# A change to a kernel

A Trainium2 kernel in raw Bass. Each change is traced through the code before it is run; then its result is given, and at the end why.

## The inputs

From the reference program:

~~~python
kernel_name = 'mk_adaln_attn_ffn_d1_seqx_r4_317c47'
~~~

The reference program's inputs, by name, type and shape:

~~~text
x: float32 [16, 256, 256]
cond_1024: float32 [16, 256]
L0_cond_w_q: float32 [256, 256]
L0_cond_b_q: float32 [256]
L0_cond_w_k: float32 [256, 256]
L0_cond_b_k: float32 [256]
L0_cond_w_v: float32 [256, 256]
L0_cond_b_v: float32 [256]
L0_cond_w_o: float32 [256, 256]
L0_cond_b_o: float32 [256]
L0_cond_w_f1: float32 [256, 1024]
L0_cond_b_f1: float32 [1024]
L0_cond_w_f2: float32 [1024, 256]
L0_cond_b_f2: float32 [256]
L0_cond_w_ada: float32 [256, 1536]
L0_cond_b_ada: float32 [1536]
L0_attn_wq: float32 [256, 256]
L0_attn_wk: float32 [256, 256]
L0_attn_wv: float32 [256, 256]
L0_attn_wgq: float32 [256, 128]
L0_attn_wgk: float32 [256, 128]
L0_attn_wgv: float32 [256, 128]
L0_attn_r_out_w: float32 [128, 256]
L0_attn_gate_local_w: float32 [16, 16]
L0_attn_gate_remote_w: float32 [16, 16]
L0_attn_w_out: float32 [256, 256]
L0_cond2_weight: float32 [256, 256]
L0_ffn_Wg: float32 [4, 256]
L0_ffn_bg: float32 [4]
L0_ffn_Wi: float32 [1024, 256]
L0_ffn_Wo: float32 [256, 1024]
L0_ffn_A: float32 [4, 4, 256]
L0_ffn_B: float32 [4, 1024, 4]
~~~

## The kernel

This version passes the check below. Parts that the changes do not touch are left out, as marked.

~~~python
import math
from contextlib import ExitStack
import numpy as np
import concourse.bass as bass
from concourse import mybir
F32 = mybir.dt.float32
F32R = mybir.dt.float32r
BF16 = mybir.dt.bfloat16
I32 = mybir.dt.int32
ALU = mybir.AluOpType
ACT = mybir.ActivationFunctionType
AX = mybir.AxisListType
NB, S, D, FF = 16, 256, 256, 1024
NT = 2 * NB
EPS = 1e-7
TMAX = float(np.float32(1.0 - 1e-5))
CL = math.atanh(TMAX)
def _beta(a, b):
    return math.exp(math.lgamma(a) + math.lgamma(b) - math.lgamma(a + b))
RT = _beta(8, 0.5) / _beta(128, 0.5)
class Meter:
    def __init__(self, fixed, each):
        self.fixed, self.each = fixed, each
# ... lines 24 to 30 stand in the diff
        return self.time(o)
    def tensor_copy(self, o, i):
        return self.time(o)
    def memset(self, o, v):
        return self.time(o)
    def reciprocal(self, o, i):
        return self.time(o)
    def scalar_tensor_tensor(self, out, **k):
        return self.time(out)
    def tensor_tensor_reduce(self, out, **k):
        return self.time(out)
    def tensor_reduce(self, o, i, *a, **k):
        return self.time(i)
    def bn_stats(self, o, i):
        return self.time(i)
    def bn_aggr(self, o, i):
        return self.time(i)
class Lane:
    done, latest = {}, 0
    def __init__(self, nc, ctx, name, usual=100, limit=16000):
        self.free, self.usual = 0, usual
        self.nc, self.ctx, self.name, self.limit = nc, ctx, name, limit
# ... lines 53 to 59 stand in the diff
        Lane.latest = max(Lane.latest, self.free)
        token = None
        if mark:
            if self.count >= self.limit:
                self.sem = self.ctx.enter_context(self.nc.semaphore(f"s_{self.name}{self.turn}"))
                self.turn += 1
                self.count = 0
            self.count += 1
            token = (self.sem, self.count)
# ... lines 69 to 74 stand in the diff
    def play(self, eng):
        seen = {}
        for fn, after, token in self.ops:
            for sem, value in after:
                if seen.get(sem.name, 0) < value:
                    seen[sem.name] = value
                    eng.wait_ge(sem, value)
            ins = fn(eng)
            if token is not None:
                ins.then_inc(token[0], 16 if token[1] == 16 and "d_" in token[0].name else 1)
# ... lines 85 to 90 left out
class Ring:
    def __init__(self, tiles):
        self.tiles, self.free = tiles, [(None, i) for i in range(len(tiles))]
    def take(self):
        assert self.free, "no tile is free"
        self.free.sort(key=lambda f: max([Lane.done.get((t[0].name, t[1]), 0) for t in flat(f[0])] + [0]))
        over, i = self.free.pop(0)
        return self.tiles[i], over, i
    def give(self, i, *over):
        self.free.append((flat(over), i))
def grab(ring):
    while not ring.free:
        yield None
    when = min(max([Lane.done.get((t[0].name, t[1]), 0) for t in flat(f[0])] + [0]) for f in ring.free)
    yield when - 100
    while not ring.free:
        yield None
    return ring.take()
def weave(*threads):
    start = max([0] + [Lane.latest])
    live = [[start, i, g, False] for i, g in enumerate(threads)]
    idle = 0
    while live:
        live.sort(key=lambda x: x[:2])
        s = live[0]
        Lane.latest = 0
        try:
            hint = next(s[2])
        except StopIteration:
            live.pop(0)
            idle = 0
            continue
        if Lane.latest:
            s[0], s[3], idle = Lane.latest, False, 0
        elif isinstance(hint, (int, float)) and hint > s[0]:
            s[0], s[3] = hint, False
        elif isinstance(hint, (int, float)):
            idle = 0
        else:
            idle += 1
            assert idle < 50 * len(live), "the stages wait for each other"
            s[3] = True
            s[0] = max(s[0], min([x[0] for x in live if not x[3]] or [s[0]])) + 1
def program(nc, A, out, nb=NB, taps=None):
    ctx = ExitStack()
    with ctx:
# ... lines 137 to 143 stand in the diff
        def load(name, dst, src, lane=sp, *after):
            sem = ctx.enter_context(nc.semaphore(f"d_{name}"))
            loads[name] = lane.dma(lambda e: e.dma_start(dst, src), sem, 16, *after)
            return loads[name]
        G = Ring([ctx.enter_context(nc.psum_tensor(f"pG{i}", [128, 512], F32)) for i in range(8)])
        X = sb("X", [128, NT, D])
        X1 = X
        GR = sb("GR", [128, 1536])
        XR = [sb(f"XR{i}", [128, 2, D]) for i in range(2)]
        ident = sb("ident", [128, 128])
        identb = sb("identb", [128, 128], BF16)
        identr = sb("identr", [128, 128])
        maskb = sb("maskb", [128, 320 + 320 + 128 + 256], BF16)
        zsel = sb("zsel", [128, 24])
        zselr = sb("zselr", [128, 24])
        hsel = sb("hsel", [128, 2])
        condT = sb("condT", [128, 2, 16])
# ... lines 161 to 163 left out
        b2 = sb("b2", [128, D])
        b1w2 = sb("b1w2", [128, 258])
        W12 = sb("W12", [128, 2, 256])
        GG = sb("GG", [128, 2, 258])
        wat = sb("wat", [128, 2, 928])
        wgkv = sb("wgkv", [128, 2, 256])
        wr = sb("wr", [128, D])
        wout = sb("wout", [128, 2, D])
        w2c = sb("w2c", [128, 2, D])
        dT = sb("dT", [128, 2, 16])
        ysT = sb("ysT", [128, 2, 16])
        WiT = sb("WiT", [128, 2, FF])
        WoT = sb("WoT", [128, 8, D])
        wrt = sb("wrt", [128, 2, 20])
        bg = sb("bg", [128, 4])
        ltm = sb("ltm", [128, 16])
        Bst = sb("Bst", [128, FF])
        mv = sb("mv", [128, NT, 2])
        bn = sb("bn", [128, 4, 6])
        rX, ssX, rX1, ssX1 = (sb(n, [128, NT]) for n in ("rX", "ssX", "rX1", "ssX1"))
        lp = sb("lp", [128, 10, NT])
        FR = sb("FR", [128, 8192])
        FA = sb("FA", [128, 10752])
        RND = sb("RND", [128, 2048])
        frp, fap = [0], [0]
        FW = sb("FW", [128, 3072])
        SQ = sb("SQ", [128, 2, 768])
        fwp = [0]
        def cut(arena, ptr, *shape):
            n = int(np.prod(shape))
            a = arena[:, ptr[0]:ptr[0] + n]
            ptr[0] += n
            assert ptr[0] <= arena.shape[1], (ptr, arena.shape)
            names = "abcdef"[:len(shape)]
            if len(shape) == 1:
                return a
            kw = {names[i]: shape[i] for i in range(1, len(shape))}
            return a.rearrange(f"p ({' '.join(names)}) -> p {' '.join(names)}", **kw)
# ... lines 202 to 204 left out
        def chain(lane, fns, *after):
            tok = after
            for fn in fns:
                tok = lane.put(fn, tok)
                yield
        def size(ap):
            return int(np.prod(ap.shape[1:]))
        def thread(fn, name, before, *free):
            for b in range(nb):
                if before:
                    yield from need(before, b)
                for kind, lag in free:
                    yield from need(kind, b - lag)
                yield from fn(b)
                T[name, b] = True
        def need(kind, b):
            while b >= 0 and (kind, b) not in T:
                yield
        def ts(o, i, s1, s2, op0, op1=None):
            if op1 is None:
                return lambda e: e.tensor_scalar(o, i, s1, None, op0)
            return lambda e: e.tensor_scalar(o, i, s1, s2, op0, op1)
        def tt(o, a, b, op):
            return lambda e: e.tensor_tensor(o, a, b, op)
        def stt(o, a, s, b, op0, op1):
            return lambda e: e.scalar_tensor_tensor(out=o, in0=a, scalar=s, in1=b, op0=op0, op1=op1)
        def red(o, i, op=ALU.add, negate=False):
            return lambda e: e.tensor_reduce(o, i, AX.X, op, negate=negate)
        def rsqrt(x, y, a, b):
            fns = [ts(a.bitcast(I32), x.bitcast(I32), 1, None, ALU.logical_shift_right),
                   ts(y.bitcast(I32), a.bitcast(I32), -1.0, float(0x5F3759DF), ALU.mult, ALU.add)]
            for _ in range(3):
                fns += [tt(a, y, y, ALU.mult), stt(b, a, -0.5, x, ALU.mult, ALU.mult),
                        stt(y, b, 1.5, y, ALU.add, ALU.mult)]
            return fns
        def mm(o, lhsT, rhs, start, stop, *after, mark=False):
            passes = 4 if rhs.dtype == F32 else 1
            cost = max(passes * size(rhs), 128 * passes) / 2.4 / (4 if lhsT.shape[-1] == 32 else 1)
            return pe.put(lambda e: e.matmul(o, lhsT, rhs, start=start, stop=stop, skip_group_check=True),
                          *after, mark=mark, cost=cost)
        def tr(o, i, *after, mark=False):
            return pe.put(lambda e: e.transpose(o, i, ident[:, :]), *after, mark=mark)
        def acopy(o, i, *after):
            return act.put(lambda e: e.activation(o, i, ACT.Copy), *after)
        turn = [0]
        def evac(o, i, *after):
            turn[0] += 1
            if turn[0] % 3 == 0:
                return dve.put(lambda e: e.tensor_copy(o, i), *after)
            return acopy(o, i, *after)
        wqkv, bqkv, wo, bo = (cut(FW, fwp, *n) for n in ((2, 768), (768,), (2, D), (D,)))
# ... lines 256 to 301 stand in the diff
                tt(a, mean, mean, ALU.mult), tt(a, a, var, ALU.add),
                ts(ss, a, 256.0, 0.0, ALU.mult, ALU.add), ts(z, ss, EPS * EPS, None, ALU.max)], *after)
            yield from chain(dve, rsqrt(z, y, a, b), dve_last())
            yield from chain(dve, [tt(t, z, y, ALU.mult), ts(t, t, TMAX, None, ALU.min),
                                   ts(q, t, -1.0, 1.0, ALU.mult, ALU.add)], dve_last())
            yield from chain(dve, [lambda e: e.reciprocal(b, q), stt(q, t, 1.0, b, ALU.add, ALU.mult)], dve_last())
            tok = act.put(lambda e: e.activation(p, q, ACT.Ln), dve_last())
            yield from chain(dve, [
                tt(z, t, t, ALU.mult), ts(a, z, 1.0 / 11, None, ALU.mult),
                stt(a, a, 1.0 / 9, z, ALU.add, ALU.mult), stt(a, a, 1.0 / 7, z, ALU.add, ALU.mult),
                stt(a, a, 1.0 / 5, z, ALU.add, ALU.mult), stt(a, a, 1.0 / 3, z, ALU.add, ALU.mult),
                stt(a, a, 1.0, t, ALU.add, ALU.mult), ts(m, t, 0.25, None, ALU.is_lt),
                stt(a, p, -0.5, a, ALU.mult, ALU.add), tt(a, a, m, ALU.mult),
                stt(a, p, 0.5, a, ALU.mult, ALU.add), tt(q, a, y, ALU.mult),
                tt(a, q, q, ALU.mult), tt(a, a, var, ALU.mult), ts(z, a, 1e-6, None, ALU.add)], dve_last(), tok)
            yield from chain(dve, rsqrt(z, y, a, b), dve_last())
            yield from chain(dve, [tt(r, q, y, ALU.mult)], dve_last())
        def dve_last():
            return (dve.sem, dve.count)
        def act_last():
            return (act.sem, act.count)
# ... lines 323 to 346 stand in the diff
        bank, over, gi = G.take()
        for j in range(12):
            for c in range(2):
                t1 = mm(bank[:, 16 * j:16 * j + 16], wada[:, c, 128 * j:128 * j + 128], condT[:, c, :], c == 0, c == 1,
                        P_("wada"), P_("cond"), mark=j == 11 and c == 1)
        for j in range(12):
            o, i = adaT[:, j, :], bank[:, 16 * j:16 * j + 16]
            if j in (2, 3, 8, 9):
                t2 = dve.put(ts(o, i, badaT[:, j:j + 1], 1.0, ALU.add, ALU.add), t1, P_("bada"))
            else:
                t2 = dve.put(ts(o, i, badaT[:, j:j + 1], None, ALU.add), t1, P_("bada"))
        G.give(gi, t2)
        bank, over, gi = G.take()
        wg2 = wada.rearrange("p c (s k n) -> p c s k n", s=2, k=3)[:, :, :, 2, :]
        for c in range(2):
            t1 = mm(bank[0:16, :].rearrange("p (s n) -> p s n", s=2), condT[:, c, :], wg2[:, c], c == 0, c == 1, over,
# ... lines 363 to 370 stand in the diff
                bank, over, gi = G.take()
                for f in range(8):
                    t1 = mm(bank[:, 0:n], w1T[:, f, 128 * ic:128 * ic + 128], w[:, f, 0:n], f == 0, f == 7, over,
                            P_("w1T"), P_("w2"), consts, mark=f == 7)
                t2 = evac(dst[:, ic, :], bank[:, 0:n], t1)
                G.give(gi, t2)
                T["w12", ic, n] = t2
        bank, over, gi = G.take()
        for f in range(8):
            t1 = mm(bank[:, 0:256], b1c[:, f:f + 1].broadcast_to([128, 128]), w2x[:, f, :], f == 0, f == 7, over)
        for f in range(8):
            t1 = mm(bank[:, 256:258], b1c[:, f:f + 1].broadcast_to([128, 128]), w1T[:, f, 256:258], f == 0, f == 7,
# ... lines 383 to 416 stand in the diff
            return finish_up(nc, ctx, (pe, act, dve, pool, sp), loads, taps, dict(X1=X1, adaT=adaT, W12=W12, GG=GG, dT=dT, b1w2=b1w2, rX=rX), setup_done)
        frp[0], fap[0] = 0, 0
        QsT = [cut(FR, frp, 8, 256) for _ in range(2)]
        KsT = [cut(FR, frp, 8, 256) for _ in range(2)]
        PT = Ring([cut(FA, fap, 512) for _ in range(8)])
        tT = cut(FA, fap, 2, 256)
        mTs = [cut(FA, fap, 2, 256), XR[0]]
        HL = RND[:, :].rearrange("p (g h a d) -> p g h a d", g=2, h=16, a=4)
        Vg = [cut(FA, fap, 2, 16, 32) for _ in range(2)]
        U = [cut(FA, fap, 768) for _ in range(2)] + [SQ[:, 1, :]]
        OT = cut(FA, fap, 4, 256)
        O = cut(FA, fap, 2, 256)
        xn = cut(FA, fap, 2, 256)
        JK = sb("JK", [128, 2, 256])
        Z = sb("Z", [128, 2, 256])
        UOs = [sb(f"UO{i}", [128, 2, 256]) for i in range(2)]
        sm = sb("sm", [128, 64, 2])
# ... lines 434 to 439 left out
        ph1 = [setup_done, T["vg", 1], [P_(k) for k in ("wqkv", "bqkv", "wo", "bo")]]
        def s_mod(b, src, mean, r, sh, base, mT, so, lag, *after):
            for t in range(2):
                i = 2 * b + t
                tk = dve.put(ts(xn[:, t, :], src[:, i, :], mean[:, i:i + 1], r[:, i:i + 1], ALU.subtract, ALU.mult), *after, T.get(("xnT", base, b - 1)))
                yield
            bank, over, gi = yield from grab(G)
            for t in range(2):
                for c in range(2):
                    tp = tr(bank[:, 256 * c + 128 * t:256 * c + 128 * t + 128], xn[:, t, 128 * c:128 * c + 128], over, tk,
                            mark=t + c == 2)
            T["xnT", base, b] = tp
            yield
            for c in range(2):
                tk = act.put(lambda e, c=c, bank=bank: e.activation(mT[:, c, :], bank[:, 256 * c:256 * c + 256], ACT.Identity,
                                                         bias=adaT[:, sh + c, b:b + 1], scale=adaT[:, sh + 2 + c, b:b + 1]),
                             tp, T.get(("mTread", base, b - lag)))
                yield
            G.give(gi, tk)
            T["mT", base, b] = tk
            bank, over, gi = yield from grab(G)
            for t in range(2):
                for c in range(2):
                    tp = tr(bank[:, 256 * t + 128 * c:256 * t + 128 * c + 128], mT[:, c, 128 * t:128 * t + 128], over, tk,
                            mark=t + c == 2)
            for t in range(2):
                tk = act.put(lambda e, t=t, bank=bank: e.activation(JK[:, t, :], bank[:, 256 * t:256 * t + 256], ACT.Square,
                                                         accum_out=sm[:, so, t:t + 1]), tp, T.get(("sm0", base, b - lag)),
                             T.get(("jk",)))
                T["jk",] = tk
                yield
            T["mss", base, b] = tk
            T["mbank"] = (bank, gi, tk, tp)
# ... lines 473 to 479 stand in the diff
            yield from chain(dve, [ts(z, sm[:, so, :], EPS * EPS, None, ALU.max)] + rsqrt(z, y, a, c_)
                             + [ts(y, y, CL, 1.0, ALU.mult, ALU.min)], T["mss", 1, b], T.get(("Uw", b - 2)))
            T["sm0", 1, b] = dve_last()
        def s_qkv(b):
            so, mT, s1 = 32 * (b % 2), mTs[b % 2], T["sm0", 1, b]
            h_b = (h_b0, h_b1)[b % 2]
            yield from need("K", b - 2)
            for t in range(2):
                while 2 * b + t >= 3 and ("Uread", 2 * b + t - 3) not in T:
# ... lines 489 to 496 left out
                for c in range(2):
                    t1 = mm(b1[:, 0:256], mT[:, c, 128 * t:128 * t + 128], wqkv[:, c, 512:768], c == 0, c == 1, o1,
# ... lines 499 to 608 left out
        def s_out(b):
# ... lines 610 to 661 left out
            for t in range(2):
                tu = dve.put(stt(UOs[b % 2][:, t, :], bank[:, 256 * t:256 * t + 256], sm[:, 7, t:t + 1], bo[:, :], ALU.mult, ALU.add),
# ... lines 664 to 667 left out
        def s_fin(b):
            yield from finish(b, 0, X, ssX, X1, UOs[b % 2], T["UO", b])
            for t in range(2):
                i = 2 * b + t
                t1 = dve.put(lambda e, i=i, t=t: e.bn_stats(bn[:, t, :], X1[:, i, :]), T["x1", b, t], T.get(("bn", t)))
# ... lines 673 to 675 left out
        def finish(b, half, src, ssx, dst, UO, tu):
            bank, over, gi = yield from grab(G)
            tp = mm(bank[:, 0:256], ident[0:16, b:b + 1].broadcast_to([16, 128]), grow[:, 256 * half:256 * half + 256],
                    True, True, over, T["grow"], mark=True)
            yield
            for t in range(2):
                tz = dve.put(tt(Z[:, t, :], UO[:, t, :], bank[:, 0:256], ALU.mult), tp, tu, T.get(("Zread",)))
                yield
            G.give(gi, tz)
            r0 = 10 + 0
            s = lambda i: sm[:, r0 + i, :]
            for t in range(2):
# ... lines 688 to 696 stand in the diff
                tx = dve.put(lambda e, t=t, i=i, JD=JD: e.tensor_tensor_reduce(out=JD[:, :], in0=src[:, i, :], in1=Z[:, t, :],
                                                                        scale=1.0, scalar=0.0, op0=ALU.mult, op1=ALU.add,
                                                                        accum_out=sm[:, r0 + 2, t:t + 1]), tz, dve_last())
                yield
            T["UOread", b] = ta
            x2 = ssx[:, 2 * b:2 * b + 2]
            nn = sm[:, r0:r0 + 2, :]
            yy = sm[:, r0 + 3:r0 + 5, :]
            aa = sm[:, r0 + 5:r0 + 7, :]
            bb = sm[:, r0 + 7:r0 + 9, :]
            zz = sm[:, r0 + 9:r0 + 11, :]
            so, nz, th, psi = s(11), s(12), s(13), s(14)
# ... lines 709 to 714 left out
            yield from chain(dve, [lambda e: e.reciprocal(psi, nz), tt(psi, psi, so, ALU.mult),
                                   tt(psi, psi, th, ALU.mult), tt(y2, psi, psi, ALU.mult), tt(y2, y2, s(1), ALU.mult),
                                   tt(xy, psi, s(2), ALU.mult), ts(xy, xy, 2.0, 1.0, ALU.mult, ALU.add),
                                   tt(Aa, xy, y2, ALU.add), tt(den, x2, y2, ALU.mult), tt(den, den, xy, ALU.add),
                                   ts(den, den, EPS, None, ALU.max), lambda e: e.reciprocal(cb, den),
                                   tt(ca, Aa, cb, ALU.mult), tt(cb, cb, psi, ALU.mult),
                                   ts(den, x2, -1.0, 1.0, ALU.mult, ALU.add), tt(cb, cb, den, ALU.mult)], tw, dve_last())
            tc = dve_last()
            for t in range(2):
                i = 2 * b + t
                o = dst[:, i, :]
                t1 = dve.put(ts(o, src[:, i, :], sm[:, r0 + 19, t:t + 1], None, ALU.mult), tc, T.get(("dstfree",)))
                yield
# ... lines 728 to 740 stand in the diff
        G.free = [(flat([f[0], ph2]), f[1]) for f in G.free]
        if taps is not None and taps.get("stop") == 1:
            return finish_up(nc, ctx, (pe, act, dve, pool, sp), loads, taps, dict(X1=X1), ph2)
        fap[0], frp[0], fwp[0] = 0, 0, 0
        QsT = [cut(FR, frp, 8, 256) for _ in range(2)]
        KsT = [cut(FR, frp, 8, 256) for _ in range(2)]
        GQsT = GR[:, 0:1024].rearrange("p (a n) -> p a n", a=4)
        GKsT = GR[:, 1024:1536].rearrange("p (a n) -> p a n", a=4)
        NMT = sb("NMT", [128, 256])
        PT = Ring([cut(FA, fap, 512) for _ in range(8)])
        PT.free = [(ph2, i) for i in range(8)]
# ... lines 752 to 756 left out
        OO = cut(FA, fap, 2, 256)
        xsT = cut(FA, fap, 2, 256)
        zT = cut(FA, fap, 2, 256)
        h0p = cut(FA, fap, 2, 128)
        UG = cut(FA, fap, 2, 258)
        RL = JK2[:, 0, :].rearrange("p (t n) -> p t n", t=2)
        rT = JK2[:, 1, :]
        xn = SQ[:, 0, 0:512].rearrange("p (t n) -> p t n", t=2)
        mT = SQ[:, 1, 0:512].rearrange("p (t n) -> p t n", t=2)
        R2 = cut(FW, fwp, 4, 512)
# ... lines 767 to 773 stand in the diff
        LTW = sb("LTW", [128, 512])
        LT = LTW[:, 0:256]
        LW = LTW[:, 256:512].rearrange("p (t s a d) -> p t s a d", t=2, s=2, a=4)
        MO = [0, 320, 640, 768]
        for v in range(2):
            pool.put(lambda e, m=Vg[v]: e.memset(m, 0.0), ph2)
            a_ = pool.put(lambda e, v=v: e.memset(GV[v], 0.0), ph2)
        pool.put(lambda e: e.memset(h0p, 0.0), ph2)
        pool.put(lambda e: e.memset(nmhl, 0.0), ph2)
# ... lines 783 to 785 left out
        init2 = [ph2, pool_last(), [P_(k) for k in ("wr", "wout", "w2c", "wrt", "bg", "ltm", "wat", "wgkv", "b2")]]
# ... lines 787 to 790 left out
        def maskmm(o, off, n, rep, over):
            rhs = maskb[:, off:off + n]
            if rep > 1:
                rhs = rhs.unsqueeze(1).broadcast_to([128, rep, n])
                o = o.rearrange("p (r n) -> p r n", r=rep)
            return mm(o, identb[:, :], rhs, True, False, over, init2)
        def f32r(a):
# ... lines 798 to 804 stand in the diff
                for c in range(2):
                    tp = mm(bank[:, 0:258], mT[:, c, 128 * t:128 * t + 128], GG[:, c, :], c == 0, c == 1, over,
                            T["mT", 2, b], mark=c == 1)
                tu = acopy(UG[:, t, :], bank[:, 0:258], tp, T.get(("UGread", b - 1)))
                G.give(gi, tu)
                yield
                tq = dve.put(lambda e, t=t, mb=mb: e.tensor_tensor_reduce(
                    out=JD[:, :], in0=mb[:, 256 * t:256 * t + 256], in1=UG[:, t, 0:256], scale=1.0, scalar=0.0,
                    op0=ALU.mult, op1=ALU.add, accum_out=sm[:, 1, t:t + 1]), tu, tk, dve_last())
# ... lines 814 to 816 left out
            yield from chain(dve, [ts(z, sm[:, 0, :], EPS * EPS, None, ALU.max)] + rsqrt(z, y, a, c_)
                             + [ts(y, y, CL, 1.0, ALU.mult, ALU.min), tt(q, sm[:, 1, :], y, ALU.mult),
                                stt(q, UG[:, :, 256], 2.0, q, ALU.mult, ALU.add), tt(q, q, y, ALU.mult),
                                ts(q, q, b1w2[:, 256:257], EPS * EPS, ALU.add, ALU.max)]
                             + rsqrt(q, z, a, c_)
                             + [ts(z, z, CL, 1.0, ALU.mult, ALU.min), tt(k, z, y, ALU.mult)], T["mss", 2, b], tq)
            ck = T["sm0", 2, b] = T["UGread", b] = dve_last()
            bank, over, gi = yield from grab(G)
            for t in range(2):
                for c in range(2):
                    tp = mm(bank[:, 256 * t:256 * t + 256], mT[:, c, 128 * t:128 * t + 128], W12[:, c, :], c == 0, c == 1,
# ... lines 828 to 833 stand in the diff
                yield
                tu = dve.put(stt(UO[:, t, :], bank[:, 256 * t:256 * t + 256], sm[:, 7, t:t + 1], UO[:, t, :],
# ... lines 836 to 842 stand in the diff
            hlturn[0] += 1
            hl = HLs[v][:, 0:n]
            hi, lo = hilo(hl, kind)
            sv = src.rearrange("p (h d) -> p h d", d=16).unsqueeze(2).broadcast_to([128, n, 2, 16])
            th = acopy(hi, sv, ready, T.get(("hlread", v)))
            yield
            tl = dve.put(tt(lo, sv, hl[:, :, 0, :].unsqueeze(2).broadcast_to([128, n, 2, 16]), ALU.subtract), th)
            yield
            return hl, v, tl
        def b_proj(b):
# ... lines 853 to 1045 left out
        def b_mix(b):
# ... lines 1047 to 1049 left out
            sem = ctx.enter_context(nc.semaphore(f"d_xr{b}"))
            T["xr", b] = sp.dma(lambda e: e.dma_start(XR[b % 2][:, :, :], xv[:, 2 * b:2 * b + 2, :]), sem, 16,
# ... lines 1052 to 1120 left out
        def b_moe(b):
# ... lines 1122 to 1203 left out
            for hf in range(4):
                R = R2[:, hf, :]
# ... lines 1206 to 1215 left out
                for j in range(2):
                    f0 = 256 * hf + 128 * j
                    tp = mm(ps[:, 256 * j:256 * j + 256], f32r(Bst[64:128, f0:f0 + 128]), f32r(LT[64:128, :]), False,
                            True, ta, mark=j == 1)
                yield
                R4 = R.rearrange("p (j n) -> p j n", j=2)
                t2 = dve.put(tt(R4, R4, rhoT[:, :].unsqueeze(1).broadcast_to([128, 2, 256]), ALU.mult), ta, tb)
# ... lines 1223 to 1237 left out
            for t in range(2):
                tx = dve.put(stt(xr[:, t, :], ob[:, 256 * t:256 * t + 256], w12[:, t, 0:1], xr[:, t, :], ALU.mult, ALU.add),
                             tp, tx, tq)
                yield
            G.give(og, tx)
            T["zread",] = tp
            T["rwread",] = tx
            sem = ctx.enter_context(nc.semaphore(f"d_out{b}"))
            T["out", b] = sp.dma(lambda e, xr=xr: e.dma_start(
# ... lines 1247 to 1254 stand in the diff
    pe, act, dve, pool, sp = lanes
    n = 0
    for name, ap in taps["out"]:
        sem = ctx.enter_context(nc.semaphore(f"d_tap{name}"))
        src = bufs[name]
        n += 1
        tok = sp.dma(lambda e, ap=ap, src=src: e.dma_start(ap, src[:]), sem, 16, done)
        sp.ops.append((lambda e: e.nop(), flat(tok), None))
    run_lanes(nc, ctx, lanes)
def run_lanes(nc, ctx, lanes):
    pe, act, dve, pool, sp = lanes
    block = ctx.enter_context(nc.Block())
    @block.tensor
    def _(e):
        pe.play(e)
    @block.scalar
    def _(e):
        act.play(e)
    @block.vector
    def _(e):
        dve.play(e)
    @block.gpsimd
    def _(e):
        pool.play(e)
    @block.sync
    def _(e):
# ... lines 1281 to 1302 left out
    zsel = np.zeros((128, 24), np.float32)
# ... lines 1304 to 1308 left out
    ltm = np.array([[1.0 if j < i else 0.0 for j in range(4)] for i in range(4)], np.float32).reshape(16)
# ... lines 1310 to 1339 left out
~~~

## The check

Each version is built for the chip and then run in the instruction-level simulator with its race detector on. The run must end, and the outputs must be finite and agree with the reference within bounds. A version can fail by a data race, a semaphore race, a deadlock, NaN or inf, wrong values, a read of memory that it has not written, or a refusal by the build. The simulator fills memory that was never written with NaN and refuses most reads of bytes that still belong to an earlier tile.

## Change 1, to the kernel above

~~~diff
--- before.py
+++ after.py
@@ -24,7 +24,7 @@
     def time(self, ap, more=0):
         return self.fixed + more + self.each * int(np.prod(ap.shape[1:]))
     def activation(self, o, i, func, bias=0.0, scale=1.0, accum_out=None):
-        return self.time(o, 100 * (not isinstance(scale, float)) + 100 * (accum_out is not None))
+        return self.time(o, 90 * (not isinstance(scale, float)) + 135 * (accum_out is not None))
     def tensor_scalar(self, o, *a):
         return self.time(o)
     def tensor_tensor(self, o, *a):
@@ -53,7 +53,7 @@
         self.ops, self.count, self.turn = [], limit, 0
     def put(self, fn, *after, mark=True, cost=None):
         after = flat(after)
-        start = max([self.free] + [Lane.done.get((s.name, v), 0) + 110 for s, v in after])
+        start = max([self.free] + [Lane.done.get((s.name, v), 0) + self.notice(s) for s, v in after])
         if cost is None:
             cost = self.usual if isinstance(self.usual, int) else fn(self.usual)
         self.free = start + cost
@@ -69,6 +69,13 @@
             Lane.done[self.sem.name, self.count] = self.free
         self.ops.append((fn, after, token))
         return token
+    def notice(self, sem):
+        src = sem.name.split("_")[1][:3]
+        if src.startswith("pe"):
+            return 197
+        if self.name == "pe":
+            return 240
+        return 34 if src == "act" == self.name else 152 if src == "act" else 128
     def dma(self, fn, sem, value, *after):
         self.ops.append((fn, flat(after), (sem, 16)))
         return (sem, value)
@@ -137,7 +144,7 @@
         def sb(name, shape, dt=F32):
             return ctx.enter_context(nc.sbuf_tensor(name, shape, dt))
         pe, act, dve, pool, sp = (
-            Lane(nc, ctx, *n) for n in (("pe", 215), ("act", Meter(190, 0.83)),
+            Lane(nc, ctx, *n) for n in (("pe", 107), ("act", Meter(53, 0.83)),
                                       ("dve", Meter(60, 1.04)), ("pool", Meter(100, 2.4)), ("sp", 0)))
         Lane.done, Lane.latest = {}, 0
         loads = {}
@@ -256,46 +263,49 @@
         xv = A["x"].rearrange("b (t p) d -> p (b t) d", p=128)
         load("cond", condT[:, :, :], A["condT"].rearrange("(c p) b -> p c b", p=128))
         load("ident", ident[:, :], A["ident"])
-        for q in range(4):
-            load(f"x{q}", X[:, 8 * q:8 * q + 8, :], xv[:, 8 * q:8 * q + 8, :], act if q % 2 else sp)
         wada = cut(FA, [0], 2, 1536)
         w1T = cut(FA, [3584], 8, 258)
         w2x = cut(FA, [3584 + 2064], 8, 256)
         b1c = cut(FA, [3584 + 2048 + 2064], 8)
-        gate = cut(FA, [3584 + 2048 + 2064 + 16], 2, 256)
-        mf = cut(FA, [3584 + 2048 + 2064 + 16 + 512], 1024)
-        gtmp = cut(FA, [3584 + 2048 + 2064 + 16 + 512 + 1024], 2, 2, 256)
-        Bf = cut(FA, [1024], 1024)
-        Bh = cut(FA, [0], 1024)
-        w2sq = cut(FA, [3072], 2, 256)
         brow = SQ[0:16, 0, 0:512]
+        early = [WiT.rearrange("p c n -> p (c n)"), WoT.rearrange("p c n -> p (c n)")]
+        mf, Bf, Bh = early[0][:, 0:1024], early[0][:, 1024:2048], early[0][:, 0:1024]
+        gate = cut(early[1], [0], 2, 256)
+        gtmp = cut(early[1], [512], 2, 2, 256)
+        w2sq = cut(early[1], [1536], 2, 256)
+        def load_x(q, lane):
+            load(f"x{q}", X[:, 8 * q:8 * q + 8, :], xv[:, 8 * q:8 * q + 8, :], lane)
+        load_x(0, act)
         load("wada", wada, A["w_ada"].rearrange("(c p) n -> p c n", p=128))
         load("bada", badaT[:, :], A["badaT"])
+        load("b1c", b1c, A["b1c"], act)
+        load("w1T", w1T[:, :, 0:256], A["w1T"].rearrange("(c p) n -> p c n", p=128))
+        load("w2", w2x, A["w2"].rearrange("(c p) n -> p c n", p=128), act)
         load("brow0", brow[:, 0:256], A["b_ada"][512:768].partition_broadcast(16))
         load("brow1", brow[:, 256:512], A["b_ada"][1280:1536].partition_broadcast(16))
         load("wqkv", wqkv, A["wqkv"].rearrange("(c p) n -> p c n", p=128))
-        load("bqkv", bqkv[:, :], A["bqkv"].partition_broadcast(128))
-        load("w1T", w1T[:, :, 0:256], A["w1T"].rearrange("(c p) n -> p c n", p=128))
-        load("w2", w2x, A["w2"].rearrange("(c p) n -> p c n", p=128), act)
-        load("b1c", b1c, A["b1c"], act)
+        load("bqkv", bqkv[:, :], A["bqkv"].partition_broadcast(128), act)
         load("wo", wo, A["w_o"].rearrange("(c p) n -> p c n", p=128))
-        load("bo", bo[:, :], A["b_o"].partition_broadcast(128))
+        load("bo", bo[:, :], A["b_o"].partition_broadcast(128), act)
+        load_x(1, sp)
+        load_x(2, act)
+        load_x(3, sp)
         load("mf", mf, A["masks"], act)
-        load("zsel", zsel[:, :], A["zsel"], act)
-        load("hsel", hsel[:, :], A["hsel"], act)
-        load("ltm", ltm[:, :], A["ltm"].partition_broadcast(128), act)
-        load("b2", b2[:, :], A["b_f2"].partition_broadcast(128), act)
         load("wat", wat[:, :, 0:896], A["wat"].rearrange("(c p) n -> p c n", p=128))
+        load("zsel", zsel[:, :], A["zsel"])
+        load("hsel", hsel[:, :], A["hsel"])
+        load("gate0", gate[:, 0, :], A["gl"].partition_broadcast(128))
+        load("gate1", gate[:, 1, :], A["gr"].partition_broadcast(128))
+        load("w2c", w2c[:, :, :], A["weight"].rearrange("(c p) n -> p c n", p=128))
+        for r in range(8):
+            load(f"B{r}", Bf[16 * r:16 * r + 16, :], A["Bc"])
         load("wgkv", wgkv[:, :, :], A["wgkv"].rearrange("(c p) n -> p c n", p=128))
-        load("gate0", gate[:, 0, :], A["gl"].partition_broadcast(128), act)
-        load("gate1", gate[:, 1, :], A["gr"].partition_broadcast(128), act)
+        load("ltm", ltm[:, :], A["ltm"].partition_broadcast(128))
+        load("b2", b2[:, :], A["b_f2"].partition_broadcast(128))
         load("wr", wr[:, :], A["r_out_w"])
         load("wout", wout[:, :, :], A["w_out"].rearrange("(c p) n -> p c n", p=128))
-        load("w2c", w2c[:, :, :], A["weight"].rearrange("(c p) n -> p c n", p=128), act)
-        load("wrt", wrt[:, :, :], A["wrt"].rearrange("(c p) n -> p c n", p=128), act)
-        load("bg", bg[:, :], A["bg"].partition_broadcast(128), act)
-        load("WiT", WiT[:, :, :], A["WiT"].rearrange("(c p) n -> p c n", p=128))
-        load("WoT", WoT[:, :, :], A["WoT"].rearrange("(c p) n -> p c n", p=128))
+        load("wrt", wrt[:, :, :], A["wrt"].rearrange("(c p) n -> p c n", p=128))
+        load("bg", bg[:, :], A["bg"].partition_broadcast(128))
         def ln_prep(mean, var, ss, r, n, *after):
             a, b, y, t, z, p, q, m = (lp[:, i, 0:n] for i in range(8))
             yield from chain(dve, [
@@ -323,24 +333,23 @@
         def pool_last():
             return (pool.sem, pool.count)
         T = {}
-        for q in range(4):
-            for i in range(8 * q, 8 * q + 8):
-                if i >= 2 * nb:
-                    continue
+        NN = 2 * nb
+        def prep(i0, i1, mv_, ss, r, *after):
+            yield from ln_prep(mv_[:, i0:i1, 0], mv_[:, i0:i1, 1], ss[:, i0:i1], r[:, i0:i1], i1 - i0, *after)
+        def stats(i0, i1):
+            for i in range(i0, i1):
                 k = i % 4
-                t1 = dve.put(lambda e, i=i, k=k: e.bn_stats(bn[:, k, :], X[:, i, :]), loads[f"x{q}"], T.get(("bn", k)))
+                t1 = dve.put(lambda e, i=i, k=k: e.bn_stats(bn[:, k, :], X[:, i, :]), loads[f"x{i // 8}"], T.get(("bn", k)))
                 T["bn", k] = dve.put(lambda e, i=i, k=k: e.bn_aggr(mv[:, i, :], bn[:, k, :]), t1)
-        NN = 2 * nb
-        for _ in ln_prep(mv[:, 0:NN, 0], mv[:, 0:NN, 1], ssX[:, 0:NN], rX[:, 0:NN], NN, T["bn", (NN - 1) % 4]):
+                yield
+            yield from prep(i0, i1, mv, ssX, rX, T["bn", (i1 - 1) % 4])
+        FIRST = min(8, NN)
+        for _ in stats(0, FIRST):
             pass
-        nmean = dve_last()
         def P_(t):
             return loads[t]
         tb = pool.put(lambda e: e.tensor_copy(identb[:, :], ident[:, :]), P_("ident"))
         pool.put(lambda e: e.tensor_copy(identr[:, :].bitcast(F32R), ident[:, :]), P_("ident"))
-        tb = pool.put(lambda e: e.tensor_copy(maskb[:, :], mf), P_("mf"))
-        pool.put(lambda e: e.tensor_copy(zselr[:, :].bitcast(F32R), zsel[:, :]), P_("zsel"))
-        pool.put(lambda e: e.tensor_scalar(wgkv[:, :, :], wgkv[:, :, :], 0.25, None, ALU.mult), P_("wgkv"))
         t1 = pool.put(lambda e: e.memset(w1T[:, :, 257:258], 0.0))
         tb = pool.put(lambda e: e.tensor_copy(w1T[:, :, 256:257], b1c.unsqueeze(2)), P_("b1c"))
         consts = pool_last()
@@ -363,8 +372,6 @@
                     mark=c == 1)
         T["grow"] = dve.put(tt(grow[:, :], bank[0:16, :], brow[:, :], ALU.add), t1, P_("brow0"), P_("brow1"))
         wada_read = t1
-        for r in range(8):
-            load(f"B{r}", Bf[16 * r:16 * r + 16, :], A["Bc"], sp, wada_read)
         G.give(gi, T["grow"])
         for ic in range(2):
             for dst, w, n in ((W12, w2x, 256), (GG, w1T, 258)):
@@ -383,34 +390,7 @@
                     mark=f == 7)
         T["b1w2"] = evac(b1w2[:, :], bank[:, 0:258], t1)
         G.give(gi, T["b1w2"])
-        for g in range(2):
-            t1 = pool.put(lambda e, g=g: e.tensor_tensor(gtmp[:, g], wat[:, :, 0:256],
-                                                         gate[:, g, :].unsqueeze(1).broadcast_to([128, 2, 256]), ALU.mult),
-                          P_("wat"), P_(f"gate{g}"))
-            for c in range(2):
-                T["wgate"] = dve.put(red(wat[:, c, 896 + 16 * g:912 + 16 * g],
-                                         gtmp[:, g, c].rearrange("p (h d) -> p h d", d=16)), t1)
-        t1 = dve.put(ts(ysT[:, :, :], condT[:, :, :], 1.0 / 16, None, ALU.mult), P_("cond"))
-        yq = lp[:, 8, 0:32].rearrange("p (c b) -> p c b", c=2)
-        t2 = dve.put(tt(yq, ysT[:, :, :], ysT[:, :, :], ALU.mult), t1)
-        t3 = pool.put(lambda e: e.tensor_tensor(w2sq, w2c[:, :, :], w2c[:, :, :], ALU.mult), P_("w2c"))
-        bank, over, gi = G.take()
-        for oc in range(2):
-            for c in range(2):
-                t1 = mm(bank[:, 16 * oc:16 * oc + 16], w2sq[:, c, 128 * oc:128 * oc + 128], yq[:, c, :], c == 0, c == 1,
-                        over, t2, t3, mark=True)
-        dz, dy, da, db = (lp[:, i, 0:32] for i in (9, 0, 1, 2))
-        for _ in chain(dve, [ts(dz, bank[:, 0:32], 1e-8, None, ALU.add)], t1, dve_last()):
-            pass
-        G.give(gi, dve_last())
-        for _ in chain(dve, rsqrt(dz, dy, da, db), dve_last()):
-            pass
-        T["dT"] = dve.put(lambda e: e.tensor_copy(dT[:, :, :], dy.rearrange("p (c b) -> p c b", c=2)), dve_last())
-        t1 = dve.put(lambda e: e.tensor_copy(Bh[:, :].bitcast(F32R), Bf[:, :]), [P_(f"B{r}") for r in range(8)], wada_read)
-        t2 = dve.put(tt(Bf[:, :], Bf[:, :], Bh[:, :], ALU.subtract), t1)
-        t3 = dve.put(ts(Bf[:, :], Bf[:, :], hsel[:, 1:2], None, ALU.mult), t2, P_("hsel"))
-        T["Bst"] = dve.put(stt(Bst[:, :].bitcast(F32R), Bh[:, :], hsel[:, 0:1], Bf[:, :], ALU.mult, ALU.add), t3)
-        setup_done = [dve_last(), act_last(), pool_last(), T["b1w2"], T["Bst"],
+        setup_done = [dve_last(), act_last(), pool_last(), T["b1w2"],
                       pe.put(lambda e: e.matmul(bank[0:2, 100:102], ident[:, 0:2], ident[:, 0:2], start=True, stop=True),
                              dve_last(), P_("ident"))]
         if taps is not None and taps.get("stop") == 0:
@@ -473,7 +453,9 @@
         def s_norm(b):
             so = 32 * (b % 2)
             yield from need("Q", b - 2)
-            yield from s_mod(b, X, mv[:, :, 0], rX, 0, 1, mTs[b % 2], so, 2, ph1)
+            while b > 3 and ("prep",) not in T:
+                yield
+            yield from s_mod(b, X, mv[:, :, 0], rX, 0, 1, mTs[b % 2], so, 2, ph1, T["prep",] if b > 3 else None)
             bank, gi, tk, tp = T["mbank"]
             G.give(gi, tk)
             z, y, a, c_ = (sm[:, so + i, :] for i in (1, 2, 3, 4))
@@ -688,9 +670,10 @@
                 ta = act.put(lambda e, t=t: e.activation(JK[:, t, :], UO[:, t, :], ACT.Square,
                                                          accum_out=sm[:, r0, t:t + 1]), tu, T.get(("finsm",)),
                              T.get(("jk",)))
+                T["jk",] = ta
                 yield
                 ta = act.put(lambda e, t=t: e.activation(JK[:, t, :], Z[:, t, :], ACT.Square,
-                                                         accum_out=sm[:, r0 + 1, t:t + 1]), tz, ta)
+                                                         accum_out=sm[:, r0 + 1, t:t + 1]), tz, T["jk",])
                 T["jk",] = ta
                 yield
                 i = 2 * b + t
@@ -728,13 +711,58 @@
                 T["x1", b, t] = dve.put(stt(o, Z[:, t, :], sm[:, r0 + 20, t:t + 1], o, ALU.mult, ALU.add), t1)
                 yield
             T["Zread",] = T["finsm",] = T["x1", b, 1]
+        def s_late():
+            yield from need("Q", 0)
+            if NN > FIRST:
+                yield from stats(FIRST, NN)
+            T["prep",] = dve_last()
+            yield from need("Q", min(3, nb - 1))
+            T["maskb"] = pool.put(lambda e: e.tensor_copy(maskb[:, :], mf), P_("mf"))
+            pool.put(lambda e: e.tensor_copy(zselr[:, :].bitcast(F32R), zsel[:, :]), P_("zsel"))
+            pool.put(lambda e: e.tensor_scalar(wgkv[:, :, :], wgkv[:, :, :], 0.25, None, ALU.mult), P_("wgkv"))
+            yield
+            for g in range(2):
+                t1 = pool.put(lambda e, g=g: e.tensor_tensor(gtmp[:, g], wat[:, :, 0:256],
+                                                             gate[:, g, :].unsqueeze(1).broadcast_to([128, 2, 256]), ALU.mult),
+                              P_("wat"), P_(f"gate{g}"))
+                for c in range(2):
+                    T["wgate"] = dve.put(red(wat[:, c, 896 + 16 * g:912 + 16 * g],
+                                             gtmp[:, g, c].rearrange("p (h d) -> p h d", d=16)), t1)
+            t1 = dve.put(ts(ysT[:, :, :], condT[:, :, :], 1.0 / 16, None, ALU.mult), P_("cond"))
+            yq = lp[:, 8, 0:32].rearrange("p (c b) -> p c b", c=2)
+            t2 = dve.put(tt(yq, ysT[:, :, :], ysT[:, :, :], ALU.mult), t1)
+            t3 = pool.put(lambda e: e.tensor_tensor(w2sq, w2c[:, :, :], w2c[:, :, :], ALU.mult), P_("w2c"))
+            bank, over, gi = yield from grab(G)
+            for oc in range(2):
+                for c in range(2):
+                    t1 = mm(bank[:, 16 * oc:16 * oc + 16], w2sq[:, c, 128 * oc:128 * oc + 128], yq[:, c, :], c == 0, c == 1,
+                            over, t2, t3, mark=True)
+            T["w2sq"] = t1
+            dz, dy, da, db = (lp[:, i, 0:32] for i in (9, 0, 1, 2))
+            yield from chain(dve, [ts(dz, bank[:, 0:32], 1e-8, None, ALU.add)], t1, dve_last())
+            G.give(gi, dve_last())
+            yield from chain(dve, rsqrt(dz, dy, da, db), dve_last())
+            T["dT"] = dve.put(lambda e: e.tensor_copy(dT[:, :, :], dy.rearrange("p (c b) -> p c b", c=2)), dve_last())
+            t1 = dve.put(lambda e: e.tensor_copy(Bh[:, :].bitcast(F32R), Bf[:, :]), [P_(f"B{r}") for r in range(8)], T["maskb"])
+            t2 = dve.put(tt(Bf[:, :], Bf[:, :], Bh[:, :], ALU.subtract), t1)
+            t3 = dve.put(ts(Bf[:, :], Bf[:, :], hsel[:, 1:2], None, ALU.mult), t2, P_("hsel"))
+            T["Bst"] = dve.put(stt(Bst[:, :].bitcast(F32R), Bh[:, :], hsel[:, 0:1], Bf[:, :], ALU.mult, ALU.add), t3)
+            yield
+            used = [dve_last(), pool_last(), T["w2sq"]]
+            load("WiT", WiT[:, :, :], A["WiT"].rearrange("(c p) n -> p c n", p=128), sp, used)
+            load("WoT", WoT[:, :, :], A["WoT"].rearrange("(c p) n -> p c n", p=128), sp, used)
+            if nb > 10:
+                yield from need("Y", 9)
+                yield from prep(0, 20, mv2, ssX1, rX1, dve_last())
         JK2 = sb("JK2", [128, 2, 256])
         JD = XR[1][:, 0, :]
         mv2 = sb("mv2", [128, NT, 2])
         weave(thread(s_norm, "N", None), thread(s_qkv, "Q", "N"), thread(s_heads, "K", "Q"), thread(s_att, "A", "K"),
-              thread(s_out, "O", "A"), thread(s_fin, "Y", "O"))
-        for _ in ln_prep(mv2[:, 0:NN, 0], mv2[:, 0:NN, 1], ssX1[:, 0:NN], rX1[:, 0:NN], NN, dve_last()):
-            pass
+              thread(s_out, "O", "A"), thread(s_fin, "Y", "O"), s_late())
+        HALF = 20 if nb > 10 else 0
+        if not HALF:
+            for _ in prep(0, NN, mv2, ssX1, rX1, dve_last()):
+                pass
         pe_end = pe.put(lambda e: e.matmul(bank[0:2, 100:102], ident[:, 0:2], ident[:, 0:2], start=True, stop=True),
                         dve_last(), [f[0] for f in G.free if f[0]])
         ph2 = [pe_end, dve_last(), act_last(), pool_last()]
@@ -767,7 +795,7 @@
         rhoT = cut(FW, fwp, 256)
         h0T = cut(FW, fwp, 2, 256)
         JD = cut(FW, fwp, 256)
-        nm = lp[:, 0:2, 0:24]
+        nm = SQ[:, 1, 512:560].rearrange("p (t n) -> p t n", t=2)
         nmhl = hall[:, 0:256].rearrange("p (t r n) -> p t r n", t=2, r=2)
         gt = [hall[:, 256 + 64 * i:320 + 64 * i].rearrange("p (t n) -> p t n", t=2) for i in range(2)]
         RW = SQ[:, 0, 512:768]
@@ -798,7 +826,10 @@
             return a.bitcast(F32R)
         def b_ffn(b):
             UO = UOs[b % 2]
-            yield from s_mod(b, X, mv2[:, :, 0], rX1, 6, 2, mT, 0, 1, init2)
+            if HALF and 2 * b >= HALF:
+                while ("prep2",) not in T:
+                    yield
+            yield from s_mod(b, X, mv2[:, :, 0], rX1, 6, 2, mT, 0, 1, init2, T.get(("prep2",)))
             mb, mgi, tk, tp = T["mbank"]
             for t in range(2):
                 bank, over, gi = yield from grab(G)
@@ -828,6 +859,7 @@
                             over, mark=t + c == 2)
             T["mTread", 2, b] = tp
             yield
+            yield from need("I", b - 2)
             for t in range(2):
                 t1 = dve.put(stt(UO[:, t, :], b1w2[:, 0:256], sm[:, 2, t:t + 1], b2[:, :], ALU.mult, ALU.add), ck,
                              P_("b2"), T.get(("UOread", b - 2)))
@@ -836,7 +868,9 @@
                                  ALU.mult, ALU.add), t1, tp)
                 yield
             G.give(gi, tu)
-            yield from finish(b, 1, X, ssX1, X, UO, tu)
+            T["UO2", b] = tu
+        def b_fin(b):
+            yield from finish(b, 1, X, ssX1, X, UOs[b % 2], T["UO2", b])
         hlturn = [0]
         def split(src, n, kind, ready):
             v = hlturn[0] % 2
@@ -1247,8 +1281,13 @@
                 out[b].rearrange("(t p) d -> p t d", p=128), xr[:, :, :]), sem, 16, tx)
             outs.append(T["out", b])
             yield
-        weave(thread(b_ffn, "F", None), thread(b_proj, "P", "F"), thread(b_max, "M", "P"), thread(b_loc, "L", "M"),
-              thread(b_mix, "X", "L"), thread(b_moe, "E", "X"))
+        def b_prep():
+            yield from need("F", 1)
+            if HALF:
+                yield from prep(HALF, NN, mv2, ssX1, rX1, ph2, dve_last())
+            T["prep2",] = dve_last()
+        weave(thread(b_ffn, "F", None), thread(b_fin, "I", "F"), thread(b_proj, "P", "I"), thread(b_max, "M", "P"), thread(b_loc, "L", "M"),
+              thread(b_mix, "X", "L"), thread(b_moe, "E", "X"), b_prep())
         sp.ops.append((lambda e: e.nop(), flat(outs), None))
         run_lanes(nc, ctx, (pe, act, dve, pool, sp))
 def finish_up(nc, ctx, lanes, loads, taps, bufs, done):
~~~

### Trace

1. The hunks in order.
- Cost meters: `activation` constants, `notice`, PE usual 107 and ACT fixed 53. These set modelled times, so they affect bank choice and weave order.
- Loads: reordered between the sp and act queues. `mf`, `Bf`, `Bh` move to WiT bytes, and `gate`, `gtmp`, `w2sq` to WoT bytes.
- Statistics: `stats(0, FIRST)` runs first and the rest goes to `s_late`.
- The `B{r}` loads lose their `wada_read` wait.
- The setup block (wgate, ysT, w2sq matmuls, dT, Bst) leaves program scope for `s_late`. `setup_done` loses `T["Bst"]`, and its dummy matmul still names `bank`.
- `s_norm` gains a prep wait; `finish` sets `T["jk",]` earlier.
- `s_late` is added, and the second-half `ln_prep` is split into `prep(0,20)` and `b_prep`.
- `nm` moves from `lp` to `SQ[:, 1, 512:560]`.
- `b_ffn` is split into `b_ffn` and `b_fin`, with `need("I", b - 2)` and `T["UO2", b]`.

2. Meter and `notice`. Semaphore names are `s_pe0`, `s_act0`, `d_x0` and the like, so `split("_")[1][:3]` gives "pe0", "act", "x0". Every name has an underscore. No wait argument is edited here, though bank choice in `take` and the weave order can shift, and with them the tokens that an instruction waits for.

3. The new arenas. `early[0]` is 2·1024 = 2048 floats: `mf` and `Bh` at 0..1024, `Bf` at 1024..2048. `early[1]` is 8·256 = 2048: `gate` 0..512, `gtmp` 512..1536, `w2sq` 1536..2048. All fit the `cut` assertion. `Bh` overwrites `mf`; its write carries `T["maskb"]`, the Pool copy that reads `mf`. Does the WiT load overwrite live data? It waits `used = [dve_last(), pool_last(), T["w2sq"]]`: Vector work through Bst, Pool work through the w2sq product, and the last PE reader. That closes it.

4. The dropped `wada_read` on the B loads. `Bf` formerly lay at FA 1024..2048, inside wada's 0..3072. It now lies in WiT bytes with no earlier user, so the wait is not needed.

5. The removed setup block and the waits that went with it. Before the change, the last program-scope `G.take()` was the w2sq bank. Its reader was the Vector instruction `ts(dz, bank[:, 0:32], ...)`, followed by more Vector work. The dummy matmul `e.matmul(bank[0:2, 100:102], ident[:, 0:2], ident[:, 0:2], ...)` waited on `dve_last(), P_("ident")`, which covered that reader.
After the change, `bank` in `s_late` is a local of that function. Among the printed program-scope lines, the last binding is the one for the b1w2 group. The lambda reads `bank` at play time, and no printed later line rebinds it in program scope. Takes so far: ada, grow, four for W12/GG, b1w2. That is seven takes from eight fresh tiles, so `bank` is normally pG6.

6. Who reads pG6? `T["b1w2"] = evac(b1w2[:, :], bank[:, 0:258], t1)`. Its engine depends on `turn`.
- ic=0: W12 gives turn 1 (ACT), GG turn 2 (ACT).
- ic=1: W12 gives turn 3, 3 % 3 == 0 (Vector); GG turn 4 (ACT).
- b1w2: turn 5, 5 % 3 == 2, so `acopy` on ScalarE.
No earlier `evac` call is printed; the adaT and grow evacuations use `dve.put` directly.
So the reader of pG6 columns 0..257 on 128 partitions is ScalarE.

7. Does the dummy matmul wait for that ScalarE read? Its waits are `dve_last()` and `P_("ident")`. With the block gone, the newest Vector token is the turn-3 evacuation of W12 at ic=1. That read is of another bank and comes before the GG and b1w2 matmuls in PE order. `T["b1w2"]` and `act_last()` stand in the `setup_done` list beside the matmul, but they are not arguments of its `pe.put`. They order later users of `ph1`, not this matmul.
PE finishes the group `b1c ... w1T[:, f, 256:258]`, whose marked last matmul releases ScalarE, and goes straight on to the dummy matmul, whose waits are long satisfied. ScalarE is then reading pG6[:, 0:258] while PE writes pG6[0:2, 100:102]. The bytes overlap and nothing orders the two. The Trainium skill's PSUM page says a TensorE write and a ScalarE read of one bank and quadrant at once raise a collision, and that bank use must be guarded by semaphores.

8. Could another chain order them? Vector's turn-3 instruction waits only on its own matmuls, so it carries nothing from the turn-5 ACT copy. `P_("ident")` is a DMA token. PE's earlier `seen` values concern loads, consts and earlier Vector or ACT work, none after turn 5. PE issues in order behind its own matmuls, which says nothing about ScalarE's completion. The pair stays unordered on every schedule, and partitions 0 and 1 of b1w2 columns 100 and 101 could receive 0/1 values from the identity.

9. Remaining places. `pe_end` names the same `bank` but waits on all `G.free` tokens, so it is ordered. In `finish`, the second Square now waits on `T["jk",]`, put just before or by another thread on the same ACT lane; each JK writer waits on the newest token. Statistics for tiles 8..31: `s_norm` for b > 3 waits on `T["prep",]`, while b ≤ 3 uses tiles 0..7 from the first pass.

10. `b_ffn` and `b_fin`. The UO write for b uses `T.get(("UOread", b - 2))`, set by `finish`, and `need("I", b - 2)` makes it exist first. `b_fin` of b follows "F" of b, so `T["UO2", b]` exists. `nm` leaves `lp`, which `b_prep` still uses; its new columns 512..560 lie past `mT`'s 0..512. `U[2] = SQ[:, 1, :]` is phase 1 only. For b ≥ 10, `b_ffn` waits on `("prep2",)`. No deadlock shows in the printed waits.

11. Weighing. The arena moves and the second-half split close on printed waits. The setup matmul, left naming the b1w2 bank after its former bank moved into `s_late`, writes columns that ScalarE is still reading, with only a stale Vector wait. It occurs early, before phase 1, and on any schedule. The one hidden doubt is a later program-scope rebinding of `bank` in unprinted lines. The forecast is a data race on a PSUM bank between PE and ScalarE.

Verdict before the run: it fails with a data race (chance of passing: 7 in 100).

### Result

The version failed with a data race.

~~~text
PsumBankConflict: PSUM bank conflict (core 0): Activation READ(pG6) and the earlier PE WRITE(pG6) both use PSUM bank 6, partitions 0-31, and nothing orders them: the earlier instruction is PE instruction #75 and engine Activation is only synchronized with PE instructions through #74.
Prior Instruction I-133 :  PE Matmult wait:S[d_ident]>=16 out=[dt.float32@pG6_set+100:[[512, 2], [1, 2]]] in=[dt.float32@ident_set:[[128, 128], [1, 2]], dt.float32@ident_set:[[128, 128], [1, 2]]] start_tensor_calc=True stop_tensor_calc=True tile_size=(128, 32) tile_position=(0, 0)  update:S[s_pe0]++1
Current Instruction I-9409 : ACT Activation wait:S[s_pe0]>=7 out=[dt.float32@b1w2_set:[[258, 128], [1, 258]]] in=[dt.float32@pG6_set:[[512, 128], [1, 258]], 0, 1, 0] func=ActivationFunctionType.Copy  update:S[s_act0]++1
~~~

## Trying a fix

Steps 5 to 8 found this fault. The earlier access is PE instruction #75, the dummy matmul into `pG6` columns 100 and 101; the later is the ScalarE Copy of 258 columns, synchronized through #74. The matmul must take the `T["b1w2"]` token; `pe_end` already waits on the bank tokens.

~~~diff
--- before.py
+++ after.py
@@ -393,5 +393,5 @@
         setup_done = [dve_last(), act_last(), pool_last(), T["b1w2"],
                       pe.put(lambda e: e.matmul(bank[0:2, 100:102], ident[:, 0:2], ident[:, 0:2], start=True, stop=True),
-                             dve_last(), P_("ident"))]
+                             dve_last(), T["b1w2"], P_("ident"))]
         if taps is not None and taps.get("stop") == 0:
             return finish_up(nc, ctx, (pe, act, dve, pool, sp), loads, taps, dict(X1=X1, adaT=adaT, W12=W12, GG=GG, dT=dT, b1w2=b1w2, rX=rX), setup_done)
~~~

The token is raised when ScalarE finishes reading `pG6`, so the dummy matmul can write only afterwards. ScalarE waits on PE only for the earlier marked matmul, so no cycle forms, and no space is added. The remaining risk is a second fault hidden by this early stop, likely in left-out lines of the attention or second phase that meet `s_late`, the moved arenas or the split `b_fin`. The printed waits there appear closed. Chance of passing: 80 in 100.

The patched version passed the check.

The pass confirms that the `T["b1w2"]` token orders the dummy matmul after the ScalarE read and that no fault stood behind this one under the check; the patched version was not run on a chip. It is a cure. It gives up the overlap of that matmul with the ScalarE copy. The arena moves and the `b_fin` split passed only together. No other printed place needs mending.

## Why change 1 failed

A PE write and another engine's read of one PSUM bank and quadrant have to be ordered. Where the write is to come second, a wait for that read's token, or for that of a later compute instruction on the reading engine, orders it. This comes from the check's message and from the Trainium skill's PSUM page. Before the change the last bank's reader was the Vector instruction `ts(dz, bank[:, 0:32], ...)`, so `dve_last()` covered it. After the change the name `bank` is left on the b1w2 bank, which ScalarE reads, and neither of the matmul's two waits covers that read. On a chip the copy into `b1w2` could come out wrong if the matmul writes before or during it (not run).

The trace in hindsight. The forecast was right. Steps 5 to 7 decided it, and what they decide holds: the rebound `bank`, its ScalarE reader, and the matmul's two waits. Two side claims are too strong and change nothing. Step 7 puts the turn-3 Vector read before the GG and b1w2 matmuls, but only the W12 matmuls that it reads come before them in PE order, and no wait printed on those groups orders the read itself. Step 8 counts ACT work among PE's earlier waits, but every bank taken in the setup is fresh, so no printed PE wait before the dummy matmul is on an ACT token. The message also settles the doubt about a later rebinding of `bank`, since the matmul writes pG6.

Recounted: seven takes give pG6, and `turn` 5 with 5 % 3 == 2 gives `acopy`. Step 6 assumed that no left-out line calls `evac` earlier; the message does not show that count, but it names ScalarE as the reader, which is what the case needs. Steps 9 and 10 rest partly on left-out lines; the patched version leaves those places as they were, and it passes.

To carry over. When a block that took a PSUM bank moves into another function, check which bank a leftover use of the same variable now names, and whether its waits cover the engine that reads that bank.
